# A change to a kernel

A Trainium2 kernel in raw Bass. Each change is traced through the code before it is run; then its result is given, and at the end why.

## The inputs

From the reference program:

~~~python
kernel_name = 'mk_xattn_ffn_d1_seqx_r4_41db5a'
~~~

The reference program's inputs, by name, type and shape:

~~~text
x: float32 [8, 256, 256]
ctx_1024: float32 [8, 120, 256]
mask_SxS2_bk1: bool [256, 120]
mask_BxS2_bf0: bool [8, 120]
L0_xattn_Wq: float32 [256, 256]
L0_xattn_bq: float32 [256]
L0_xattn_Wk: float32 [256, 256]
L0_xattn_bk: float32 [256]
L0_xattn_Wv: float32 [256, 256]
L0_xattn_bv: float32 [256]
L0_xattn_Wo: float32 [256, 256]
L0_xattn_bo: float32 [256]
L0_ffn_router_w: float32 [256, 8]
L0_ffn_router_b: float32 [8]
L0_ffn_expert_w: float32 [8, 256, 256]
L0_ffn_expert_b: float32 [8, 256]
~~~

## The kernel

This version passes the check below. Parts that the changes do not touch are left out, as marked.

~~~python
from contextlib import ExitStack
import concourse.bass as bass
from concourse import mybir
F32 = mybir.dt.float32
F32R = mybir.dt.float32r
BF16 = mybir.dt.bfloat16
U8 = mybir.dt.uint8
U32 = mybir.dt.uint32
I32 = mybir.dt.int32
ALU = mybir.AluOpType
ACT = mybir.ActivationFunctionType
AX_X = mybir.AxisListType.X
P = 128
BIG = float(2 ** 100)
EPS = 1e-5
def xattn_moe_kernel(nc, x, ctx_in, masks_in, pads_in, Wq, Wk, Wv, Wo, bq_bk, bv, bo,
                     router_w, router_b, expert_w, expert_b, out):
    B, T, D = x.shape
    S = 120
    Q = 30
    E = router_w.shape[1]
    H = 16
    DK = D // H
    SCALE = 1.0 / float(DK) ** 0.5
    KC = D // P
    TH = T // P
    G = 4
    NQ = H // G
    NP = TH * 2
    NF = 8
    NT = B * TH
    NJ = S // Q
    FB = (0, 5, B)
    NSP = [(FB[p + 1] - FB[p]) * TH for p in range(2)]
    NBP = [n + E - 1 for n in NSP]
    NB = sum(NBP)
    HR = 20
    CW = D + 4
    C_GATE, C_ID, C_MEAN, C_DEV = D, D + 1, D + 2, D + 3
    NS = max(NSP)
    CAPR = P + NS * P
    U0 = CAPR // P
    es = ExitStack()
    bias_d = nc.dram_tensor("expert_bias_parts", [2, E, D], F32).ap()
    rows_d = [nc.dram_tensor(f"rows_by_expert_{p}", [E * CAPR, CW], F32).ap() for p in range(2)]
    out_rows = out.rearrange("b t d -> (b t) d")
    with es:
        def sb(name, shape, dt=F32):
            return es.enter_context(nc.sbuf_tensor(name, shape, dt))
        def sem(name):
            return es.enter_context(nc.semaphore(name))
# ... lines 52 to 67 left out
        bo_b = sb("bo_b", [P, D])
# ... lines 69 to 74 left out
        xr = sb("xr", [P, NT, CW])
# ... lines 76 to 89 left out
        nm = sb("nm", [P, 2, TH, KC, P], BF16)
# ... lines 91 to 97 left out
        on = sb("on", [P, TH, D])
        oT = sb("oT", [P, KC, T])
        st2 = sb("st2", [P, TH, 6])
        rs2 = sb("rs2", [P, NT])
        nb2 = sb("nb2", [P, NT])
        ve2 = sb("ve2", [P, TH])
        hT = sb("hT", [P, KC, T])
        utri = sb("utri", [P, P], BF16)
        onesb = sb("onesb", [P, P], BF16)
        bo3 = sb("bo3", [P, D], BF16)
        bor = sb("bor", [P, 2, D])
        tri8 = sb("tri8", [P, E, E])
        j128 = sb("j128", [P, E, NS])
        jblk = sb("jblk", [P, NBP[0]])
        jrow = sb("jrow", [P, NBP[0]])
        zer = sb("zer", [P, CW])
        oh = sb("oh", [P, NT, E], BF16)
        cum = sb("cum", [P, NT + 2, E], BF16)
        tot = sb("tot", [P, E])
        cmpn = sb("cmpn", [P, E, NS])
# ... lines 118 to 143 left out
        ps = [es.enter_context(nc.psum_tensor(f"ps{i}", [P, 512], F32)) for i in range(8)]
        TR, PJ, OV = ps[0], ps[1], ps[7]
        SC = ps[2:6]
        RT = ps[6]
        RTk = RT[:, :].rearrange("p (k t) -> p k t", k=KC)
        TRk = TR[:, :].rearrange("p (k t) -> p k t", k=KC)
        PJk = PJ[:, :].rearrange("p (k t) -> p k t", k=KC)
        OVg = OV[:, :].rearrange("p (g t) -> p g t", g=2)
        def tile_row(r):
            return slice(32 * r, 32 * r + 32)
        def keys_of(ap):
            return ap.rearrange("p (j q) -> p j q", j=NJ)[:, :, 0:Q]
        NCONST = 19
        NLATE = 12
        S_ = {}
        def s(name):
            if name not in S_:
                S_[name] = sem(name)
            return S_[name]
        for n in ("d_w0 d_w1 d_w2 d_w3 d_e d_bqk d_mk d_kp d_bv d_bias d_z0 d_z1 d_c0 d_c1 d_sc0 d_sc1 d_ebs d_ebp "
                  "c_pool c_nm c_late c_ebp c_warm c_dve c_va v_bv a_T a_mk a_kbH a_kbL "
                  "g_r1 g_r2 p_xT p_q p_k p_v p_st p_pv p_mx p_T p_ot p_on p_op p_hT p_lg "
                  "v_kp a_xT a_qH a_kH a_exp a_oT a_hT a_hn a_le "
                  "v_ve1 v_xn v_qL v_kL v_va v_mx v_on v_x1 v_ve2 v_nb v_lc v_oh "
                  "a_ov g_bo p_rk v_slot v_be a_eb v_eb p_bT a_bT a_ob p_by v_by "
                  "dve").split() + [f"d_x{b}" for b in range(B)] + [f"d_hb{i}" for i in range(HR)] + [f"d_o{i}" for i in range(HR)]:
            s(n)
        block = es.enter_context(nc.Block())
        ITER = range(-1, B)
        def phase(b):
            return int(b >= FB[1])
        def phase_of_block(j):
            return int(j >= NBP[0])
        def place_in_cum(t):
            return t + phase(t // TH)
        def hidden_bank(b):
            return PJk if B - 3 <= b < B - 1 else TRk
        TURN = [SC[0][:, 0:D], SC[1][:, 0:D]]
        PROD = [SC[2][:, 0:D], SC[3][:, 0:D], OV[:, 0:D]]
        def tiles(b):
            return slice(TH * b, TH * b + TH)
        @block.sync
        def _(sp):
            def load(b):
                sp.dma_start(xr[:, tiles(b), 0:D], x[b].rearrange("(h p) d -> p h d", p=P)).then_inc(s(f"d_x{b}"), 16)
            load(0)
            sp.dma_start(ctxs[:, 0, :, :], ctx_in[:, 0, :, :]).then_inc(s("d_c0"), 16)
            sp.dma_start(bqk[:, :, :], bq_bk).then_inc(s("d_bqk"), 16)
            sp.dma_start(am8[:, :], masks_in).then_inc(s("d_mk"), 16)
            sp.wait_ge(s("c_pool"), 1)
            for r in range(NP):
                sp.dma_start(kp8[32 * r + Q:32 * r + Q + 1, :, :], pads_in).then_inc(s("d_kp"), 16)
            load(1)
            sp.dma_start(bv_b[:, :], bv.partition_broadcast(P)).then_inc(s("d_bv"), 16)
            sp.dma_start(rb_b[:, :], router_b.partition_broadcast(P)).then_inc(s("d_bias"), 16)
            sp.dma_start(eb[:, :], expert_b).then_inc(s("d_bias"), 16)
            sp.dma_start(r_nat[:, :, :], router_w.rearrange("(k p) e -> p k e", p=P)).then_inc(s("d_bias"), 16)
            for n in range(3):
                sp.dma_start(bo_b[32 * n:32 * n + 1, :], bo.rearrange("(o d) -> o d", o=1)).then_inc(s("d_bias"), 16)
            sp.wait_ge(s("d_w2"), 16)
            for b in range(2, B):
                load(b)
            for k in range(KC):
                sp.dma_start(ew[:, k, :, :], expert_w.rearrange("e (k p) d -> k p e d", p=P)[k]).then_inc(s("d_e"), 16)
            sp.wait_ge(s("c_dve"), 2)
            zeros = zer[:, :].unsqueeze(1).to_broadcast([P, E, CW])
            sp.dma_start(rows_d[0].rearrange("(e r) d -> r e d", e=E)[0:P], zeros).then_inc(s("d_z0"), 16)
            sp.wait_ge(s("a_eb"), 1)
            sp.wait_ge(s("v_eb"), 1)
            sp.dma_start(bias_d.rearrange("n e d -> e n d"), ebs[:, :, :].bitcast(F32)).then_inc(s("d_ebs"), 16)
            sp.wait_ge(s("d_ebs"), 16)
            sp.wait_ge(s("c_ebp"), 2 + E // 2)
            for n in range(2):
                sp.dma_start(ebp[n:n + 1, :, :].bitcast(F32), bias_d[n:n + 1]).then_inc(s("d_ebp"), 16)
            sp.dma_start(rows_d[1].rearrange("(e r) d -> r e d", e=E)[0:P], zeros).then_inc(s("d_z1"), 16)
            rows = {}
            def load_addresses(p, n):
                some = range(n, min(n + 4, NBP[p]))
                _, values = nc.values_load_multi_w_load_instructions(
                    ra[0:1, p, some.start:some.stop], (mybir.EngineType.SP,), min_val=0, max_val=E * CAPR - P,
                    skip_runtime_bounds_check_because="a block starts at most CAPR - P rows into its expert's range")
                rows.update(zip(some, values))
            def load_block(j):
                p = phase_of_block(j)
                n = j - NBP[0] * p
                if n % 4 == 0 and n:
                    load_addresses(p, n)
                if j >= HR:
                    sp.wait_ge(s(f"d_o{j % HR}"), 16 * (j // HR))
                sp.dma_start(hb[:, j % HR, :], rows_d[p][bass.ds(rows[n], P), :]).then_inc(s(f"d_hb{j % HR}"), 16)
            for p in range(2):
                sp.wait_ge(s("v_be"), 2 * p + 1)
                load_addresses(p, 0)
                sp.wait_ge(s(f"d_z{p}"), 16)
                sp.wait_ge(s(f"d_sc{p}"), 16 * NSP[p])
                for j in range(NBP[p]):
                    load_block(NBP[0] * p + j)
            for i in range(HR):
                sp.wait_ge(s(f"d_o{i}"), 16 * len([j for j in range(NB) if j % HR == i]))
        @block.gpsimd
        def _(pool):
# ... lines 245 to 263 left out
                               base=DK - 1, pattern=[[DK, 8]], channel_multiplier=-1).then_inc(c, 1)
            for kb in (kbH, kbL):
                pool.memset(kb[:, :, :, :, :].rearrange("p n k e (j q) -> p (n k e j) q", j=NJ)[:, :, Q:32].bitcast(F32),
                            0.0).then_inc(c, 1)
            pool.affine_select(out=identb[:, :], in_=identb[:, :], compare_op=ALU.not_equal, fill=1.0,
                               base=0, pattern=[[-1, P]], channel_multiplier=1).then_inc(c, 1)
            for e in range(2):
                pool.tensor_copy(keys_of(msel[:, e, :]),
                                 idq[:, e:e + 1].unsqueeze(2).to_broadcast([P, NJ, Q])).then_inc(c, 1)
            pool.memset(nm[:, :, :, :, :], 0.0).then_inc(s("c_nm"), 1)
            def late_constants():
                n = s("c_late")
                pool.iota(iota8[:, :], pattern=[[1, E]], base=0, channel_multiplier=0,
                          allow_small_or_imprecise_dtypes=True).then_inc(n, 1)
                pool.memset(utri[:, :], 1.0).then_inc(n, 1)
                pool.memset(tri8[:, :, :], 1.0).then_inc(n, 1)
                pool.memset(onesb[:, :], 1.0).then_inc(n, 1)
                pool.iota(j128[:, :, :], pattern=[[CAPR, E], [P, NS]], base=P, channel_multiplier=0,
                          allow_small_or_imprecise_dtypes=True).then_inc(n, 1)
                pool.iota(jrow[:, :], pattern=[[P, NBP[0]]], base=0, channel_multiplier=0,
                          allow_small_or_imprecise_dtypes=True).then_inc(n, 1)
                pool.iota(jblk[:, :], pattern=[[1, NBP[0]]], base=0, channel_multiplier=0,
                          allow_small_or_imprecise_dtypes=True).then_inc(n, 1)
                for p in range(2):
                    pool.iota(cum[:, TH * FB[p] + p, :], pattern=[[U0, E]], base=1, channel_multiplier=0,
                              allow_small_or_imprecise_dtypes=True).then_inc(n, 1)
                pool.iota(xr[:, :, C_ID].bitcast(I32), pattern=[[P, NT]], base=0, channel_multiplier=1).then_inc(n, 1)
                pool.wait_ge(n, NLATE - 2)
                pool.affine_select(out=utri[:, :], in_=utri[:, :], compare_op=ALU.is_gt, fill=0.0,
                                   base=0, pattern=[[1, P]], channel_multiplier=-1).then_inc(n, 1)
                pool.affine_select(out=tri8[:, :, :], in_=tri8[:, :, :], compare_op=ALU.is_ge, fill=0.0,
                                   base=0, pattern=[[1, E], [-1, E]], channel_multiplier=0).then_inc(n, 1)
            def bias_operands():
                n = s("c_ebp")
                pool.memset(oner[:, :].bitcast(F32), 0.0).then_inc(n, 1)
                for e in range(0, E, 2):
                    pool.memset(ebp[:, e:e + 2, :].bitcast(F32), 0.0).then_inc(n, 1)
                pool.wait_ge(n, 1)
                pool.memset(oner[0:2, :].bitcast(F32), 1.0).then_inc(n, 1)
            def rsqrt1(b):
                pool.wait_ge(s("v_ve1"), b + 1)
                if b >= 1:
                    pool.wait_ge(s("v_xn"), b)
                pool.tensor_tensor(rs1[:, :], ve1[:, :], mhalf[:, :], ALU.pow).then_inc(s("g_r1"), 1)
            def output_bias():
                n = s("g_bo")
                pool.wait_ge(s("d_bias"), 16 * 6)
                pool.memset(bo3[:, :], 0.0).then_inc(n, 1)
                pool.wait_ge(n, 1)
                pool.tensor_copy(bo3[0:1, :], bo_b[0:1, :]).then_inc(n, 1)
                pool.tensor_copy(bo3[32:33, :], bo_b[32:33, :]).then_inc(n, 1)
                pool.tensor_copy(bo3[64:65, :], bo_b[64:65, :]).then_inc(n, 1)
                pool.wait_ge(n, 4)
                pool.tensor_tensor(bor[32:33, 0, :], bo_b[32:33, :], bo3[32:33, :], ALU.subtract).then_inc(n, 1)
                pool.tensor_tensor(bor[64:65, 0, :], bo_b[64:65, :], bo3[64:65, :], ALU.subtract).then_inc(n, 1)
                pool.wait_ge(n, 6)
                pool.tensor_copy(bo3[32:33, :], bor[32:33, 0, :]).then_inc(n, 1)
                pool.tensor_copy(bo3[64:65, :], bor[64:65, 0, :]).then_inc(n, 1)
                pool.wait_ge(n, 8)
                pool.tensor_tensor(bor[64:65, 1, :], bor[64:65, 0, :], bo3[64:65, :], ALU.subtract).then_inc(n, 1)
                pool.wait_ge(n, 9)
                pool.tensor_copy(bo3[64:65, :], bor[64:65, 1, :]).then_inc(n, 1)
                pool.wait_ge(n, 10)
            def rsqrt2(b):
                pool.wait_ge(s("v_ve2"), b + 1)
                pool.tensor_tensor(rs2[:, tiles(b)], ve2[:, :], mhalf[:, :], ALU.pow).then_inc(s("g_r2"), 1)
            def scatter(b):
                p = phase(b)
                if b == FB[p]:
                    pool.wait_ge(s(f"d_z{p}"), 16)
                    pool.wait_ge(s("c_late"), NLATE)
                pool.wait_ge(s("v_slot"), b + 1)
                for t in range(TH * b, TH * b + TH):
                    pool.indirect_dma_start(rows_d[p], bass.IndirectOffsetOnAxis(ap=slot[:, t:t + 1], axis=0),
                                            xr[:, t, :], None).then_inc(s(f"d_sc{p}"), 16)
            def store_block(j):
                pool.wait_ge(s("v_by"), j + 1)
                pool.indirect_dma_start(out_rows, bass.IndirectOffsetOnAxis(
                    ap=hb[:, j % HR, C_ID:C_ID + 1].bitcast(U32), axis=0), ob[:, j % HR, :], None,
                    bounds_check=B * T - 1, oob_is_err=False).then_inc(s(f"d_o{j % HR}"), 16)
            rsqrt1(0)
            rsqrt1(1)
            for i in ITER:
                A, C = i + 2, i - 1
                if i == -1:
                    late_constants()
                if 0 <= i - 3:
                    scatter(i - 3)
                if A + 1 < B:
                    rsqrt1(A + 1)
                if i == -1:
                    output_bias()
                if i == 1:
                    bias_operands()
                if 0 <= C < B:
                    rsqrt2(C)
            scatter(B - 3)
            store_block(0)
            rsqrt2(B - 1)
            for j in range(1, 4):
                store_block(j)
# ... lines 365 to 369 left out
        RT_LG = RT[:, 256:256 + TH * E].rearrange("p (h e) -> p h e", h=TH)
        RT_RK = RT[:, 272:272 + TH * E].rearrange("p (h e) -> p h e", h=TH)
        RT_TOT = RT[:, 288:288 + E]
        RTb = RT[:, 0:KC * T // 2].bitcast(BF16).rearrange("p (c t) -> p c t", c=KC)
        @block.tensor
        def _(pe):
            def three(out_ap, l, r):
                n = 0
                for k in range(KC):
                    for a, c in ((l[0], r[0]), (l[0], r[1]), (l[1], r[0])):
                        n += 1
                        t = pe.matmul(out_ap, a(k), c(k), start=(n == 1), stop=(n == 3 * KC))
                return t
            def turn4(bank, src):
                for k in range(KC):
                    for h in range(TH):
                        t = pe.transpose(bank[:, k, h * P:(h + 1) * P], src(h, k), identf[:, :])
                return t
            def full(out_ap, l, r):
                for k in range(KC):
                    t = pe.matmul(out_ap, l(k), r(k), start=(k == 0), stop=(k == KC - 1))
                return t
            def a_keys(b):
                if b == 0:
                    pe.wait_ge(s("d_w1"), 16)
                pe.wait_ge(s("d_c1") if b else s("d_c0"), 16)
                for m in range(KC):
                    t = full(TR[:, m * S:(m + 1) * S], lambda k: w_nat[:, 1, k, m * P:(m + 1) * P],
                             lambda k: keys_of(ctxs[:, b, k, :]))
                t.then_inc(s("p_k"), 1)
            def a_values(b):
                if b == 0:
                    pe.wait_ge(s("d_w2"), 16)
                read("v_kL", b)
                full(TR[:, 0:D], lambda k: ctxs[:, b, k, :], lambda k: w_nat[:, 2, k, :]).then_inc(s("p_v"), 1)
            def a_x_turn(b):
                pe.wait_ge(s("v_xn"), b + 1)
                turn4(PJk, lambda h, k: xn[:, h, k * P:(k + 1) * P]).then_inc(s("p_xT"), 1)
            def a_queries(b):
                pe.wait_ge(s("a_xT"), b + 1)
                if b == 0:
                    pe.wait_ge(s("d_w0"), 16)
                for m in range(KC):
                    t = full(PJk[:, m, :], lambda k: w_nat[:, 0, k, m * P:(m + 1) * P], lambda k: xT[:, k, :])
                t.then_inc(s("p_q"), 1)
            def mx(b, h):
                if h == 0:
                    if b == 0:
                        pe.wait_ge(s("a_mk"), 3)
                    pe.wait_ge(s("v_kp"), 1 if b == 0 else 2)
                for j in range(NJ):
                    for r in range(NP):
                        if j == 0 and b >= 1:
                            pe.wait_ge(s("a_exp"), 2 * NP * (b - 1) + NP * h + r + 1)
                        elif j == 0 and h == 1:
                            pe.wait_ge(s("v_mx"), r + 1)
                        pe.matmul(SC[r][:, 0:G * S].rearrange("p (g s) -> p g s", g=G)[:, :, j * Q:(j + 1) * Q],
                                  am[tile_row(r), j, h * P:(h + 1) * P],
                                  idb[tile_row(r), b, j * Q:(j + 1) * Q].unsqueeze(1).to_broadcast([32, G, Q]),
# ... lines 429 to 439 left out
            def turn_max(b):
                pe.wait_ge(s("v_mx"), 2 * NP * (b + 1))
                for c in range(KC):
                    for h in range(TH):
                        t = pe.transpose(RTb[:, c, h * P:(h + 1) * P], nm[:, b % 2, h, c, :], identb[:, :])
                t.then_inc(s("p_T"), 1)
            def st(b, e):
                if e == 0:
                    pe.wait_ge(s("v_mx"), 2 * NP * (b + 1))
                for j in range(NJ):
                    for r in range(NP):
                        if j == 0 and e == 1 and b + 1 < B:
                            pe.wait_ge(s("v_mx"), 2 * NP * (b + 1) + r + 1)
                        elif j == 0 and e == 1:
                            pe.wait_ge(s("a_exp"), 2 * NP * b + r + 1)
                        pe.matmul(SC[r][tile_row(j), :], idq[tile_row(r), :],
                                  am[tile_row(r), j, :].unsqueeze(1).to_broadcast([32, KC, T]), start=True, stop=False)
# ... lines 457 to 462 left out
                for c in range(KC):
                    for n3, (kb, q) in enumerate(((kbH, qH), (kbL, qH), (kbH, qL))):
                        for r in range(NP):
                            t = pe.matmul(SC[r][:, c * T:(c + 1) * T], kb[tile_row(r), b % 3, c, e, :],
                                          q[tile_row(r), b % 3, c, :], start=False, stop=(c == KC - 1 and n3 == 2))
                            if c == KC - 1 and n3 == 2:
                                t.then_inc(s("p_st"), 1)
            def pv(b, g):
                pe.wait_ge(s("a_exp"), 2 * (NQ * b + g) + 2)
                pe.wait_ge(s("v_va"), b + 1)
                if g % 2 == 0 and NQ * b + g:
                    pe.wait_ge(s("a_ov"), 2 * b + g // 2)
                for j in range(G):
                    t = pe.matmul(OVg[32 * j:32 * j + 32, g % 2, :], va[:, b % 3, G * g + j, :, :],
                                  pr[:, 2 * (g % 2) + j // 2, j % 2, :], start=True, stop=True)
                t.then_inc(s("p_pv"), 1)
            def c_out_turn(b):
                pe.wait_ge(s("a_ov"), 2 * b + 2)
                for h, bank in ((1, PJ), (0, TR)):
                    if h == 0:
                        read("v_va", b + 3)
                    else:
                        read("v_x1", b - 1)
                        read("v_qL", b + 2)
                    for g in range(H // G):
                        t = pe.transpose(bank[:, g * P:(g + 1) * P], ou[:, g, h * P:(h + 1) * P], identf[:, :])
                    t.then_inc(s("p_ot"), 1)
            def c_norm_turn(b):
                pe.wait_ge(s("v_on"), TH * (b + 1))
                turn4(TRk, lambda h, k: on[:, h, k * P:(k + 1) * P]).then_inc(s("p_on"), 1)
            def c_project(b):
                pe.wait_ge(s("a_oT"), b + 1)
                if b == 0:
                    pe.wait_ge(s("d_w3"), 16)
                    pe.wait_ge(s("c_late"), NLATE)
                    pe.wait_ge(s("g_bo"), 10)
                for h in range(TH):
                    pe.matmul(PJk[:, h, :], onesb[:, :], bo3[:, :], start=True, stop=False)
                    for k in range(KC):
                        t = pe.matmul(PJk[:, h, :], oT[:, k, h * P:(h + 1) * P], w_nat[:, 3, k, :],
                                      start=False, stop=(k == KC - 1))
                t.then_inc(s("p_op"), 1)
            def c_hidden_turn(b):
                pe.wait_ge(s("a_hn"), b + 1)
                turn4(hidden_bank(b), lambda h, k: xr[:, TH * b + h, k * P:(k + 1) * P]).then_inc(s("p_hT"), 1)
            def c_logits(b):
                pe.wait_ge(s("a_hT"), b + 1)
                if b == 0:
                    pe.wait_ge(s("d_bias"), 16 * 6)
                if b >= 1:
                    pe.wait_ge(s("v_lc"), b)
                    pe.wait_ge(s("v_slot"), b)
                if b == FB[1]:
                    pe.wait_ge(s("v_be"), 2)
                for h in range(TH):
                    t = full(RT_LG[:, h, :], lambda k: hT[:, k, h * P:(h + 1) * P], lambda k: r_nat[:, k, :])
                t.then_inc(s("p_lg"), 1)
            def r_ranks(b):
                pe.wait_ge(s("v_oh"), b + 1)
                if b >= 1:
                    pe.wait_ge(s("v_slot"), b)
                for h in range(TH):
                    t = TH * b + h
                    pe.matmul(RT_RK[:, h, :], utri[:, :], oh[:, t, :], start=True, stop=False)
                    m = pe.matmul(RT_RK[:, h, :], onesb[:, :], cum[:, place_in_cum(t), :], start=False, stop=True)
                if b + 1 in FB:
                    m = pe.matmul(RT_TOT, onesb[:, :], cum[:, place_in_cum(t) + 1, :], start=True, stop=True)
                m.then_inc(s("p_rk"), 1)
            experts = {}
            def block_step(j):
                if j < NB:
                    p = phase_of_block(j)
                    n = j - NBP[0] * p
                    if n == 0:
                        pe.wait_ge(s("v_be"), 2 * p + 2)
                    if n % 4 == 0:
                        some = range(n, min(n + 4, NBP[p]))
# ... lines 540 to 544 left out
                    if j == 0:
                        pe.wait_ge(s("v_mx"), 2 * NP * B)
                        pe.wait_ge(s("a_exp"), 2 * NP * B)
                    if j >= 2:
                        pe.wait_ge(s("a_bT"), j - 1)
                    for k in range(KC):
                        t = pe.transpose(TURN[j % 2][:, k * P:(k + 1) * P],
                                         hb[:, j % HR, k * P:(k + 1) * P], identf[:, :])
                    t.then_inc(s("p_bT"), 1)
                if j >= 2:
                    m = j - 2
                    e = experts.pop(m)
                    pe.wait_ge(s("a_bT"), m + 1)
                    if m == 0:
                        pe.wait_ge(s("d_ebp"), 32)
                        pe.wait_ge(s("c_ebp"), 2 + E // 2)
                        pe.wait_ge(s("d_e"), 16 * KC)
                    if m >= 3:
                        pe.wait_ge(s("v_by"), m - 2)
                    prod = PROD[m % 3].rearrange("p (o d) -> p o d", o=1)
                    pe.matmul(prod, oner[:, :], ebp[:, bass.ds(e, 1), :], start=True, stop=False)
                    for k in range(KC):
                        t = pe.matmul(prod, bT[:, m % 3, k, :], ew[:, k, bass.ds(e, 1), :], start=False, stop=(k == KC - 1))
                    t.then_inc(s("p_by"), 1)
            def read(name, b, per=1):
                if 0 <= b < B:
                    pe.wait_ge(s(name), per * (b + 1))
            def keep_warm(n, bank=SC[3]):
                for _ in range(n):
                    pe.matmul(bank[:, :], warm[:, 0:P], warm[:, :], start=True, stop=True)
# ... lines 575 to 583 left out
            for i in ITER:
                A, M, C, R = i + 2, i + 1, i - 1, i - 2
# ... lines 586 to 683 left out
        def _(act):
            def block_copy(m):
                act.wait_ge(s("p_bT"), m + 1)
                if m >= 3:
                    act.wait_ge(s("p_by"), m - 2)
                act.activation(bT[:, m % 3, :, :], TURN[m % 2], ACT.Copy).then_inc(s("a_bT"), 1)
            def block_residual(m):
                if m >= HR:
                    act.wait_ge(s(f"d_o{m % HR}"), 16 * (m // HR))
                row = hb[:, m % HR, :]
                act.activation(ob[:, m % HR, :], row[:, 0:D], ACT.Identity, scale=row[:, C_DEV:C_DEV + 1],
                               bias=row[:, C_MEAN:C_MEAN + 1]).then_inc(s("a_ob"), 1)
            def block_step(j):
                if j < NB:
                    block_copy(j)
                if j >= 1:
                    block_residual(j - 1)
            def exp(b, e):
                for r in range(NP):
                    act.wait_ge(s("p_st"), 2 * NP * b + NP * e + r + 1)
                    if b or e:
                        act.wait_ge(s("p_pv"), NQ * b + 2 * e - 1 + r // 2)
                    act.activation(pr[:, r, :, :], SC[r][:, :], ACT.Exp, scale=SCALE, bias=kpf[:, b:b + 1]).then_inc(s("a_exp"), 1)
            def out_copy(b, half):
                act.wait_ge(s("p_pv"), 4 * b + 2 * half + 2)
                if b >= 1:
                    act.wait_ge(s("p_ot"), TH * b)
                act.activation(ou[:, 2 * half:2 * half + 2, :], OVg, ACT.Copy).then_inc(s("a_ov"), 1)
            def keys_high(b):
                act.wait_ge(s("p_k"), b + 1)
                if b >= 1:
                    act.wait_ge(s("v_kL"), b)
                    act.wait_ge(s("a_kbH"), b)
                for m in range(KC):
                    act.activation(kH[:, m, :], TR[:, m * S:(m + 1) * S], ACT.Identity,
                                   bias=bqk[:, 1, m:m + 1]).then_inc(s("a_kH"), 1)
            def x_high(b):
                act.wait_ge(s("p_xT"), b + 1)
                if b >= 1:
                    act.wait_ge(s("p_q"), b)
                act.activation(xT[:, :, :], PJ[:, :], ACT.Copy).then_inc(s("a_xT"), 1)
            def queries_high(b):
                act.wait_ge(s("p_q"), b + 1)
                for m in range(KC):
                    act.activation(qH[:, b % 3, m, :], PJk[:, m, :], ACT.Identity,
                                   bias=bqk[:, 0, m:m + 1]).then_inc(s("a_qH"), 1)
            def gate_exp(b):
                act.wait_ge(s("v_lc"), b + 1)
                act.activation(le[:, :, :], lc[:, :, :], ACT.Exp).then_inc(s("a_le"), 1)
            def norm_high(b):
                act.wait_ge(s("p_on"), b + 1)
                if b >= 1:
                    act.wait_ge(s("p_op"), b)
                act.activation(oT[:, :, :], TR[:, :], ACT.Copy).then_inc(s("a_oT"), 1)
            def hidden_high(b):
                act.wait_ge(s("p_hT"), b + 1)
                if b >= 1:
                    act.wait_ge(s("p_lg"), b)
                act.activation(hT[:, :, :], hidden_bank(b), ACT.Copy).then_inc(s("a_hT"), 1)
            def max_copy(b):
                act.wait_ge(s("p_T"), b + 1)
                act.activation(tX[:, b % 2, :, :], RTb, ACT.Copy).then_inc(s("a_T"), 1)
            def hidden(b):
                act.wait_ge(s("v_nb"), b + 1)
                for h in range(TH):
                    t = TH * b + h
                    a = act.activation(xr[:, t, 0:D], xr[:, t, 0:D], ACT.Identity, scale=rs2[:, t:t + 1],
                                       bias=nb2[:, t:t + 1])
                a.then_inc(s("a_hn"), 1)
            def masks():
                act.wait_ge(s("d_mk"), 16)
                act.wait_ge(s("c_pool"), 11)
                act.activation(ones_row[:, :], idq[:, Q:Q + 1], ACT.Copy, scale=-BIG).then_inc(s("a_mk"), 1)
                act.activation(kpf[:, :], am8[:, NJ * T:NJ * T + B], ACT.Copy, scale=-BIG).then_inc(s("a_mk"), 1)
                act.wait_ge(s("a_mk"), 2)
                act.activation(am[:, :, :], am8[:, 0:NJ * T].rearrange("p (j t) -> p j t", j=NJ), ACT.Identity, scale=-BIG,
                               bias=ones_row[:, 0:1]).then_inc(s("a_mk"), 1)
            def keys_masked_high(b):
                act.wait_ge(s("a_kH"), KC * (b + 1))
                if b >= 3:
                    act.wait_ge(s("p_st"), 2 * NQ * (b - 2))
                if b == 0:
                    act.wait_ge(s("c_dve"), 4)
                for e in range(2):
                    a = act.activation(kbH[:, b % 3, :, e, :].rearrange("p k (j q) -> p k j q", j=NJ)[:, :, :, 0:Q],
                                       kH[:, :, :].rearrange("p k (j q) -> p k j q", j=NJ).bitcast(F32), ACT.Copy,
                                       scale=ind[:, e:e + 1])
                a.then_inc(s("a_kbH"), 1)
            def keys_masked_low(b):
                act.wait_ge(s("v_kL"), b + 1)
                for e in range(2):
                    a = act.activation(kbL[:, b % 3, :, e, :].rearrange("p k (j q) -> p k j q", j=NJ)[:, :, :, 0:Q],
                                       kL[:, b % 2, :, :].rearrange("p k (j q) -> p k j q", j=NJ), ACT.Copy,
                                       scale=ind[:, e:e + 1])
                a.then_inc(s("a_kbL"), 1)
            def split_expert_bias():
                act.wait_ge(s("d_bias"), 16 * 6)
                act.activation(ebs[:, 0, :], eb[:, :], ACT.Copy).then_inc(s("a_eb"), 1)
            act.dma_start(w_nat[:, 1, :, :], Wk).then_inc(s("d_w1"), 16)
            act.dma_start(w_nat[:, 0, :, :], Wq).then_inc(s("d_w0"), 16)
            act.wait_ge(s("c_warm"), 1)
            act.activation(lc[:, 0, 0:1], warm[:, 0:1], ACT.Exp)
            act.wait_ge(s("d_c0"), 16)
            act.dma_start(w_nat[:, 2, :, :], Wv).then_inc(s("d_w2"), 16)
            act.dma_start(ctxs[:, 1:B, :, :], ctx_in[:, 1:B, :, :]).then_inc(s("d_c1"), 16)
            act.dma_start(w_nat[:, 3, :, :], Wo).then_inc(s("d_w3"), 16)
# ... lines 790 to 796 left out
            for i in ITER:
                A, M, C, R = i + 2, i + 1, i - 1, i - 2
# ... lines 799 to 865 left out
        def _(v):
            cnt = [0]
            def link(ins):
                cnt[0] += 1
                ins.then_inc(s("dve"), 1)
                v.wait_ge(s("dve"), cnt[0])
# ... lines 872 to 876 left out
            def ln_stats(b, stt, mvt, vet, name):
                for h in range(TH):
                    i = v.bn_stats(stt[:, h, :], xr[:, TH * b + h, 0:D])
                link(i)
                for h in range(TH):
                    i = v.bn_aggr(mvt[:, h, :], stt[:, h, :])
                link(i)
                v.tensor_scalar(vet[:, :], mvt[:, :, 1], EPS, None, ALU.add).then_inc(s(name), 1)
            def ln1_stats(b):
                v.wait_ge(s(f"d_x{b}"), 16)
                if b >= 1:
                    v.wait_ge(s("g_r1"), b)
                    v.wait_ge(s("v_xn"), b)
                ln_stats(b, st1, mv1, ve1, "v_ve1")
            def ln1_apply(b):
                v.wait_ge(s("g_r1"), b + 1)
                if b >= 1:
                    v.wait_ge(s("p_xT"), b)
                for h in range(TH):
                    i = v.tensor_scalar(xn[:, h, :], xr[:, TH * b + h, 0:D], mv1[:, h, 0:1], rs1[:, h:h + 1],
                                        ALU.subtract, ALU.mult)
                i.then_inc(s("v_xn"), 1)
            def keys_low(bn):
                v.wait_ge(s("a_kH"), KC * (bn + 1))
                if bn >= 2:
                    v.wait_ge(s("a_kbL"), bn - 1)
                for m in range(KC):
                    i = v.scalar_tensor_tensor(out=kL[:, bn % 2, m, :], in0=TR[:, m * S:(m + 1) * S],
                                               scalar=bqk[:, 1, m:m + 1], in1=kH[:, m, :].bitcast(F32),
                                               op0=ALU.add, op1=ALU.subtract)
                i.then_inc(s("v_kL"), 1)
            def padded_keys(lo, hi):
                v.tensor_tensor(idb[:, lo:hi, :].rearrange("p b (j q) -> p (b j) q", j=NJ),
                                kp8[:, lo:hi, :].rearrange("p b (j q) -> p (b j) q", j=NJ),
                                idq[:, 0:Q].unsqueeze(1).to_broadcast([P, (hi - lo) * NJ, Q]), ALU.add).then_inc(s("v_kp"), 1)
            def keys_of_a_batch():
                v.tensor_reduce(keys_in[:, :], idq[:, 0:Q], AX_X, ALU.add).then_inc(s("c_va"), 1)
                v.wait_ge(s("c_va"), 1)
                v.tensor_copy(va[:, :, :, 1, :].rearrange("p n h d -> p (n h) d"),
                              keys_in[:, 0:1].unsqueeze(2).to_broadcast([P, 3 * H, DK])).then_inc(s("c_va"), 1)
                v.wait_ge(s("d_bv"), 16)
                v.tensor_scalar(bv_b[:, :], bv_b[:, :], keys_in[:, 0:1], None, ALU.mult).then_inc(s("v_bv"), 1)
                v.wait_ge(s("v_bv"), 1)
            def values(bn):
                v.wait_ge(s("p_v"), bn + 1)
                if bn >= 3:
                    v.wait_ge(s("p_pv"), NQ * (bn - 2))
                v.tensor_tensor(va[:, bn % 3, :, 0, :], TR[:, 0:D].rearrange("p (h d) -> p h d", h=H),
                                bv_b[:, :].rearrange("p (h d) -> p h d", h=H), ALU.add).then_inc(s("v_va"), 1)
            def empty_rows(b):
                v.wait_ge(s("v_mx"), 2 * NP * (b + 1))
                link(v.tensor_scalar(mg[:, :], nm[:, b % 2, :, 0, 0], BIG / 2, None, ALU.is_lt))
                link(v.reciprocal(mr[:, :], mg[:, :]))
                link(v.tensor_tensor(nanf[:, b % 2, :], mg[:, :], mr[:, :], ALU.mult))
            def queries_low(bn):
                pn = bn % 3
                v.wait_ge(s("a_qH"), KC * (bn + 1))
                if bn >= 3:
                    v.wait_ge(s("p_st"), 2 * NQ * (bn - 2))
                for m in range(KC):
                    i = v.scalar_tensor_tensor(out=qL[:, pn, m, :], in0=PJk[:, m, :], scalar=bqk[:, 0, m:m + 1],
                                               in1=qH[:, pn, m, :].bitcast(F32), op0=ALU.add, op1=ALU.subtract)
                i.then_inc(s("v_qL"), 1)
            def route_logits(b):
# ... lines 941 to 946 left out
                v.tensor_tensor(lc[:, :, :], lg[:, :, :], mx8[:, :, 0:1].to_broadcast([P, TH, E]),
                                ALU.subtract).then_inc(s("v_lc"), 1)
                for h in range(TH):
                    i = v.max_index(ix8[:, h, :], mx8[:, h, :], lg[:, h, :])
# ... lines 951 to 966 left out
            def slots(b):
                v.wait_ge(s("p_rk"), b + 1)
                link(v.tensor_tensor(rk[:, :, :], RT_RK, oh[:, tiles(b), :], ALU.mult))
                v.tensor_reduce(slot[:, tiles(b)], rk[:, :, :], AX_X, ALU.max).then_inc(s("v_slot"), 1)
            def block_counts(p):
                if p == 0:
                    v.wait_ge(s("a_T"), B)
                link(v.tensor_copy(tot[:, :], RT_TOT))
                link(v.tensor_tensor(cmpn[:, :, :], tot[:, :].unsqueeze(2).to_broadcast([P, E, NS]), j128[:, :, :], ALU.is_gt))
                link(v.tensor_reduce(nblk[:, :], cmpn[:, :, :], AX_X, ALU.add))
                link(v.tensor_tensor(trin[:, :, :], tri8[:, :, :], nblk[:, :].unsqueeze(1).to_broadcast([P, E, E]), ALU.mult))
                link(v.tensor_reduce(endb[:, :], trin[:, :, :], AX_X, ALU.add))
            def block_rows(p):
# ... lines 980 to 988 left out
                link(v.tensor_tensor(pl, pl, mn, ALU.mult))
                v.tensor_reduce(ra[:, p, 0:n], pl, AX_X, ALU.max).then_inc(s("v_be"), 1)
            def block_experts(p):
                n = NBP[p]
                link(v.tensor_reduce(bef[:, 0:n], done[:, 0:n, 1:E + 1], AX_X, ALU.add))
                v.tensor_scalar(be[:, p, 0:n], bef[:, 0:n], float(E - 1), None, ALU.min).then_inc(s("v_be"), 1)
            def maxima(b, h):
                if h == 0 and b == 0:
                    v.wait_ge(s("c_nm"), 1)
                if h == 0 and b >= 2:
                    v.wait_ge(s("p_T"), b - 1)
                for r in range(NP):
                    v.wait_ge(s("p_mx"), 2 * NP * b + NP * h + r + 1)
                    v.tensor_reduce(nm[:, b % 2, h, :, 32 * r:32 * r + 2],
                                    SC[r][:, 0:G * S].rearrange("p (c e s) -> p c e s", c=KC, e=2),
                                    AX_X, ALU.max, negate=True).then_inc(s("v_mx"), 1)
            def normalise(b):
                if b >= 1:
                    v.wait_ge(s("p_on"), b)
                o4 = [bank[:, :].rearrange("p (n z d) -> p n z d", n=H, z=2) for bank in (TR, PJ)]
                for n, h in enumerate((1, 0)):
                    v.wait_ge(s("p_ot"), TH * b + n + 1)
                    link(v.reciprocal(rd[:, h, :], o4[h][:, :, 1, 0]))
                    v.scalar_tensor_tensor(out=on[:, h, :].rearrange("p (n d) -> p n d", n=H), in0=o4[h][:, :, 0, :],
                                           scalar=nanf[:, b % 2, h:h + 1],
                                           in1=rd[:, h, :].unsqueeze(2).to_broadcast([P, H, DK]),
                                           op0=ALU.mult, op1=ALU.mult).then_inc(s("v_on"), 1)
            def residual(b):
                v.wait_ge(s("p_op"), b + 1)
                v.tensor_tensor(xr[:, tiles(b), 0:D], xr[:, tiles(b), 0:D], PJk, ALU.add).then_inc(s("v_x1"), 1)
                v.wait_ge(s("v_x1"), b + 1)
                if b >= 1:
                    v.wait_ge(s("v_nb"), b)
                ln_stats(b, st2, xr[:, tiles(b), C_MEAN:C_MEAN + 2], ve2, "v_ve2")
            def hidden_offset(b):
                v.wait_ge(s("g_r2"), b + 1)
                v.tensor_tensor(xr[:, tiles(b), C_DEV], ve2[:, :], rs2[:, tiles(b)], ALU.mult)
                v.scalar_tensor_tensor(out=nb2[:, tiles(b)], in0=xr[:, tiles(b), C_MEAN], scalar=-1.0, in1=rs2[:, tiles(b)],
                                       op0=ALU.mult, op1=ALU.mult).then_inc(s("v_nb"), 1)
            def block_out(m):
                v.wait_ge(s("p_by"), m + 1)
                v.wait_ge(s("a_ob"), m + 1)
                v.scalar_tensor_tensor(out=ob[:, m % HR, :], in0=PROD[m % 3], scalar=hb[:, m % HR, C_GATE:C_GATE + 1],
                                       in1=ob[:, m % HR, :], op0=ALU.mult, op1=ALU.add).then_inc(s("v_by"), 1)
            def block_step(j):
                if j >= 2:
                    block_out(j - 2)
            ln1_stats(0)
            v.wait_ge(s("c_pool"), NCONST)
            v.tensor_reduce(ind[:, :], ind8[:, :].rearrange("p (r e) -> p e r", e=2), AX_X, ALU.add).then_inc(s("c_dve"), 1)
            ln1_apply(0)
            v.wait_ge(s("d_bqk"), 16)
            keys_low(0)
            v.wait_ge(s("d_kp"), 16 * NP)
            padded_keys(0, 2)
            ln1_stats(1)
            queries_low(0)
            keys_of_a_batch()
            values(0)
            ln1_apply(1)
            for i in ITER:
                A, M, C, R = i + 2, i + 1, i - 1, i - 2
                isA, isM, isS, isC, isR = (0 <= n < B for n in (A, M, i, C, R))
                for f in range(NF):
                    if f == 0:
                        if i == -1:
                            maxima(M, 0)
# ... lines 1056 to 1067 left out
                            block_rows(0)
                            block_experts(0)
                    if f == 2:
                        if isM and i >= 0:
                            maxima(M, 0)
                    if f == 4:
                        if i == -1:
                            maxima(M, 1)
                            values(A)
                        if i == -1:
                            padded_keys(2, B)
                        if A + 1 < B:
                            ln1_stats(A + 1)
                    if f == 5:
                        if isR and i < B - 1:
                            if R == 0:
                                v.wait_ge(s("c_late"), NLATE)
                            route_logits(R)
                        if A + 1 < B:
                            ln1_apply(A + 1)
# ... lines 1088 to 1094 left out
                    if f == 7:
                        if isR and i < B - 1:
                            route_choice(R)
                        if isC:
                            residual(C)
                        if i == B - 1:
                            route_logits(R)
                        if A + 1 < B:
                            keys_low(A + 1)
                        if isM:
                            empty_rows(M)
                        if i == 0:
                            v.wait_ge(s("a_eb"), 1)
                            v.tensor_tensor(ebs[:, 1, :], eb[:, :], ebs[:, 0, :].bitcast(F32),
                                            ALU.subtract).then_inc(s("v_eb"), 1)
            normalise(B - 1)
            hidden_offset(B - 2)
            route_choice(B - 3)
            slots(B - 3)
            block_step(2)
            residual(B - 1)
            block_step(3)
# ... lines 1117 to 1137 left out
_OUTS = [((8, 256, 256), 'float32')]
def _tiles(a):
    return a.reshape(a.shape[0] // P, P, -1).transpose(1, 0, 2)
def _layouts(np, inputs):
    i = {n.replace("L0_xattn_", "").replace("L0_ffn_", ""): np.asarray(a) for n, a in inputs.items()}
    D, H = i["Wq"].shape[0], 16
    DK = D // H
# ... lines 1145 to 1147 left out
    B, S = ctx.shape[1:]
    NJ, Q = 4, 30
    ctx = ctx.reshape(D // P, P, B, NJ, Q).transpose(1, 2, 0, 3, 4)
    ctx = np.concatenate([ctx, np.zeros_like(ctx[..., 0:2])], -1).reshape(P, B, D // P, P)
    T = i["mask_SxS2_bk1"].shape[0]
# ... lines 1153 to 1162 left out
def kernel(**inputs):
# ... lines 1164 to 1169 left out
    for name, a in _layouts(_np, inputs).items():
        a = _np.ascontiguousarray(a)
        arrays[f"in_{name}_dram"] = a
        args.append(nc.dram_tensor(f"in_{name}_dram", a.shape, _mybir.dt.from_np(a.dtype), kind="ExternalInput").ap())
    for i, (shape, dtype) in enumerate(_OUTS):
        dt = _mybir.dt.from_np(_np.dtype(dtype))
        args.append(nc.dram_tensor(f"out_{i}_dram", shape, dt, kind="ExternalOutput").ap())
# ... lines 1177 to 1180 left out
~~~

## The check

Each version is built for the chip and then run in the instruction-level simulator with its race detector on. The run must end, and the outputs must be finite and agree with the reference within bounds. A version can fail by a data race, a semaphore race, a deadlock, NaN or inf, wrong values, a read of memory that it has not written, or a refusal by the build. The simulator fills memory that was never written with NaN and refuses most reads of bytes that still belong to an earlier tile. The race detector takes semaphore waits and drains, with what follows from them, as order. Queue order serves between TensorE's matmuls and transposes, except in the row-tile case below; on another engine it does not order a compute instruction's write after an earlier compute instruction's read, whatever the distance. It also counts as data races, when nothing orders them, two engines on one PSUM bank and 32-partition quadrant, reads included; two matmuls from different row tiles of one tiling mode into one bank and quadrant; and two Pool instructions in which different Q7 cores both read or both write the same 16 partitions, the cores being counted from each operand's start partition. A wait on an engine's compute instruction covers its earlier compute instructions. Most reads of SBUF or PSUM bytes last written under another tensor's name are refused, padding included.

## Change 1, to the kernel above

~~~diff
--- before.py
+++ after.py
@@ -104,8 +104,6 @@
         hT = sb("hT", [P, KC, T])
         utri = sb("utri", [P, P], BF16)
         onesb = sb("onesb", [P, P], BF16)
-        bo3 = sb("bo3", [P, D], BF16)
-        bor = sb("bor", [P, 2, D])
         tri8 = sb("tri8", [P, E, E])
         j128 = sb("j128", [P, E, NS])
         jblk = sb("jblk", [P, NBP[0]])
@@ -165,7 +163,7 @@
                   "g_r1 g_r2 p_xT p_q p_k p_v p_st p_pv p_mx p_T p_ot p_on p_op p_hT p_lg "
                   "v_kp a_xT a_qH a_kH a_exp a_oT a_hT a_hn a_le "
                   "v_ve1 v_xn v_qL v_kL v_va v_mx v_on v_x1 v_ve2 v_nb v_lc v_oh "
-                  "a_ov g_bo p_rk v_slot v_be a_eb v_eb p_bT a_bT a_ob p_by v_by "
+                  "a_ov v_bo p_rk v_slot v_be a_eb v_eb p_bT a_bT a_ob p_by v_by "
                   "dve").split() + [f"d_x{b}" for b in range(B)] + [f"d_hb{i}" for i in range(HR)] + [f"d_o{i}" for i in range(HR)]:
             s(n)
         block = es.enter_context(nc.Block())
@@ -190,16 +188,15 @@
             sp.dma_start(ctxs[:, 0, :, :], ctx_in[:, 0, :, :]).then_inc(s("d_c0"), 16)
             sp.dma_start(bqk[:, :, :], bq_bk).then_inc(s("d_bqk"), 16)
             sp.dma_start(am8[:, :], masks_in).then_inc(s("d_mk"), 16)
+            load(1)
             sp.wait_ge(s("c_pool"), 1)
             for r in range(NP):
                 sp.dma_start(kp8[32 * r + Q:32 * r + Q + 1, :, :], pads_in).then_inc(s("d_kp"), 16)
-            load(1)
             sp.dma_start(bv_b[:, :], bv.partition_broadcast(P)).then_inc(s("d_bv"), 16)
             sp.dma_start(rb_b[:, :], router_b.partition_broadcast(P)).then_inc(s("d_bias"), 16)
             sp.dma_start(eb[:, :], expert_b).then_inc(s("d_bias"), 16)
             sp.dma_start(r_nat[:, :, :], router_w.rearrange("(k p) e -> p k e", p=P)).then_inc(s("d_bias"), 16)
-            for n in range(3):
-                sp.dma_start(bo_b[32 * n:32 * n + 1, :], bo.rearrange("(o d) -> o d", o=1)).then_inc(s("d_bias"), 16)
+            sp.dma_start(bo_b[:, :], bo.partition_broadcast(P)).then_inc(s("d_bias"), 16)
             sp.wait_ge(s("d_w2"), 16)
             for b in range(2, B):
                 load(b)
@@ -270,7 +267,6 @@
             for e in range(2):
                 pool.tensor_copy(keys_of(msel[:, e, :]),
                                  idq[:, e:e + 1].unsqueeze(2).to_broadcast([P, NJ, Q])).then_inc(c, 1)
-            pool.memset(nm[:, :, :, :, :], 0.0).then_inc(s("c_nm"), 1)
             def late_constants():
                 n = s("c_late")
                 pool.iota(iota8[:, :], pattern=[[1, E]], base=0, channel_multiplier=0,
@@ -305,25 +301,6 @@
                 if b >= 1:
                     pool.wait_ge(s("v_xn"), b)
                 pool.tensor_tensor(rs1[:, :], ve1[:, :], mhalf[:, :], ALU.pow).then_inc(s("g_r1"), 1)
-            def output_bias():
-                n = s("g_bo")
-                pool.wait_ge(s("d_bias"), 16 * 6)
-                pool.memset(bo3[:, :], 0.0).then_inc(n, 1)
-                pool.wait_ge(n, 1)
-                pool.tensor_copy(bo3[0:1, :], bo_b[0:1, :]).then_inc(n, 1)
-                pool.tensor_copy(bo3[32:33, :], bo_b[32:33, :]).then_inc(n, 1)
-                pool.tensor_copy(bo3[64:65, :], bo_b[64:65, :]).then_inc(n, 1)
-                pool.wait_ge(n, 4)
-                pool.tensor_tensor(bor[32:33, 0, :], bo_b[32:33, :], bo3[32:33, :], ALU.subtract).then_inc(n, 1)
-                pool.tensor_tensor(bor[64:65, 0, :], bo_b[64:65, :], bo3[64:65, :], ALU.subtract).then_inc(n, 1)
-                pool.wait_ge(n, 6)
-                pool.tensor_copy(bo3[32:33, :], bor[32:33, 0, :]).then_inc(n, 1)
-                pool.tensor_copy(bo3[64:65, :], bor[64:65, 0, :]).then_inc(n, 1)
-                pool.wait_ge(n, 8)
-                pool.tensor_tensor(bor[64:65, 1, :], bor[64:65, 0, :], bo3[64:65, :], ALU.subtract).then_inc(n, 1)
-                pool.wait_ge(n, 9)
-                pool.tensor_copy(bo3[64:65, :], bor[64:65, 1, :]).then_inc(n, 1)
-                pool.wait_ge(n, 10)
             def rsqrt2(b):
                 pool.wait_ge(s("v_ve2"), b + 1)
                 pool.tensor_tensor(rs2[:, tiles(b)], ve2[:, :], mhalf[:, :], ALU.pow).then_inc(s("g_r2"), 1)
@@ -342,17 +319,17 @@
                     ap=hb[:, j % HR, C_ID:C_ID + 1].bitcast(U32), axis=0), ob[:, j % HR, :], None,
                     bounds_check=B * T - 1, oob_is_err=False).then_inc(s(f"d_o{j % HR}"), 16)
             rsqrt1(0)
+            pool.memset(nm[:, :, :, :, :], 0.0).then_inc(s("c_nm"), 1)
             rsqrt1(1)
             for i in ITER:
                 A, C = i + 2, i - 1
                 if i == -1:
                     late_constants()
-                if 0 <= i - 3:
-                    scatter(i - 3)
                 if A + 1 < B:
                     rsqrt1(A + 1)
-                if i == -1:
-                    output_bias()
+                if 0 <= i - 3:
+                    pool.wait_ge(s("p_st"), 2 * NP * (i + 1))
+                    scatter(i - 3)
                 if i == 1:
                     bias_operands()
                 if 0 <= C < B:
@@ -416,7 +393,7 @@
                 if h == 0:
                     if b == 0:
                         pe.wait_ge(s("a_mk"), 3)
-                    pe.wait_ge(s("v_kp"), 1 if b == 0 else 2)
+                    pe.wait_ge(s("v_kp"), 1 if b < 2 else 2)
                 for j in range(NJ):
                     for r in range(NP):
                         if j == 0 and b >= 1:
@@ -494,13 +471,10 @@
                 pe.wait_ge(s("a_oT"), b + 1)
                 if b == 0:
                     pe.wait_ge(s("d_w3"), 16)
-                    pe.wait_ge(s("c_late"), NLATE)
-                    pe.wait_ge(s("g_bo"), 10)
                 for h in range(TH):
-                    pe.matmul(PJk[:, h, :], onesb[:, :], bo3[:, :], start=True, stop=False)
                     for k in range(KC):
                         t = pe.matmul(PJk[:, h, :], oT[:, k, h * P:(h + 1) * P], w_nat[:, 3, k, :],
-                                      start=False, stop=(k == KC - 1))
+                                      start=(k == 0), stop=(k == KC - 1))
                 t.then_inc(s("p_op"), 1)
             def c_hidden_turn(b):
                 pe.wait_ge(s("a_hn"), b + 1)
@@ -508,7 +482,7 @@
             def c_logits(b):
                 pe.wait_ge(s("a_hT"), b + 1)
                 if b == 0:
-                    pe.wait_ge(s("d_bias"), 16 * 6)
+                    pe.wait_ge(s("d_bias"), 16 * 4)
                 if b >= 1:
                     pe.wait_ge(s("v_lc"), b)
                     pe.wait_ge(s("v_slot"), b)
@@ -519,6 +493,8 @@
                 t.then_inc(s("p_lg"), 1)
             def r_ranks(b):
                 pe.wait_ge(s("v_oh"), b + 1)
+                if b == 0:
+                    pe.wait_ge(s("c_late"), NLATE)
                 if b >= 1:
                     pe.wait_ge(s("v_slot"), b)
                 for h in range(TH):
@@ -777,7 +753,7 @@
                                        scale=ind[:, e:e + 1])
                 a.then_inc(s("a_kbL"), 1)
             def split_expert_bias():
-                act.wait_ge(s("d_bias"), 16 * 6)
+                act.wait_ge(s("d_bias"), 16 * 4)
                 act.activation(ebs[:, 0, :], eb[:, :], ACT.Copy).then_inc(s("a_eb"), 1)
             act.dma_start(w_nat[:, 1, :, :], Wk).then_inc(s("d_w1"), 16)
             act.dma_start(w_nat[:, 0, :, :], Wq).then_inc(s("d_w0"), 16)
@@ -896,6 +872,12 @@
                     i = v.tensor_scalar(xn[:, h, :], xr[:, TH * b + h, 0:D], mv1[:, h, 0:1], rs1[:, h:h + 1],
                                         ALU.subtract, ALU.mult)
                 i.then_inc(s("v_xn"), 1)
+            def output_bias(b):
+                if b == 0:
+                    v.wait_ge(s("d_bias"), 16 * 4)
+                v.wait_ge(s("v_xn"), b + 1)
+                v.tensor_tensor(xr[:, tiles(b), 0:D], xr[:, tiles(b), 0:D],
+                                bo_b[:, :].unsqueeze(1).to_broadcast([P, TH, D]), ALU.add).then_inc(s("v_bo"), 1)
             def keys_low(bn):
                 v.wait_ge(s("a_kH"), KC * (bn + 1))
                 if bn >= 2:
@@ -1015,6 +997,7 @@
                                            op0=ALU.mult, op1=ALU.mult).then_inc(s("v_on"), 1)
             def residual(b):
                 v.wait_ge(s("p_op"), b + 1)
+                v.wait_ge(s("v_bo"), b + 1)
                 v.tensor_tensor(xr[:, tiles(b), 0:D], xr[:, tiles(b), 0:D], PJk, ALU.add).then_inc(s("v_x1"), 1)
                 v.wait_ge(s("v_x1"), b + 1)
                 if b >= 1:
@@ -1039,11 +1022,11 @@
             ln1_apply(0)
             v.wait_ge(s("d_bqk"), 16)
             keys_low(0)
+            ln1_stats(1)
             v.wait_ge(s("d_kp"), 16 * NP)
             padded_keys(0, 2)
-            ln1_stats(1)
+            keys_of_a_batch()
             queries_low(0)
-            keys_of_a_batch()
             values(0)
             ln1_apply(1)
             for i in ITER:
@@ -1074,8 +1057,8 @@
                         if i == -1:
                             maxima(M, 1)
                             values(A)
-                        if i == -1:
-                            padded_keys(2, B)
+                        if isS:
+                            output_bias(i)
                         if A + 1 < B:
                             ln1_stats(A + 1)
                     if f == 5:
@@ -1104,6 +1087,7 @@
                         if isM:
                             empty_rows(M)
                         if i == 0:
+                            padded_keys(2, B)
                             v.wait_ge(s("a_eb"), 1)
                             v.tensor_tensor(ebs[:, 1, :], eb[:, :], ebs[:, 0, :].bitcast(F32),
                                             ALU.subtract).then_inc(s("v_eb"), 1)
~~~

### Trace

1. Hunks in order.
 - Buffers `bo3` and `bor` go; semaphore `g_bo` becomes `v_bo`.
 - SP: `load(1)` precedes the `c_pool` wait; three one-row `bo_b` loads become one broadcast onto all of `bo_b` (`d_bias` now 4 DMAs).
 - Pool: the `nm` memset moves between `rsqrt1(0)` and `rsqrt1(1)`; `output_bias` goes; `scatter(i-3)` moves after `rsqrt1(A + 1)` and gains a `p_st` wait.
 - PE: `mx` waits `v_kp` 1 for b < 2; `c_project` loses the bias matmul and two waits; `c_logits` waits 64; `r_ranks(0)` waits `c_late`.
 - ACT: `split_expert_bias` waits 64.
 - Vector: a new `output_bias(b)` adds `bo_b` into `xr`; `residual` waits `v_bo`; the preamble is reordered; `padded_keys(2, B)` moves to i = 0, f = 7.

2. Removed names. Do printed uses of `bo3`, `bor` or `g_bo` remain? The readers were Pool `output_bias` and `c_project`, and both uses are deleted. `onesb` remains and is still used by `r_ranks`. SBUF use falls by 512 + 2048 bytes per partition.

3. `d_bias` count. The increments are `rb_b`, `eb`, `r_nat` and `bo_b`: 4 × 16 = 64. The printed waits are in `c_logits`, `split_expert_bias` and `output_bias`, all at 64, the full total. No partial count is used, so the Trainium skill's warning that a shared DMA count can be filled by another transfer does not bite. Vector reads `rb_b` in `route_logits`, which is partly left out; any wait there is not seen. `bo_b` is [P, D], and `bo.partition_broadcast(P)` has the form already used for `bv_b`, so all 128 partitions are written before Vector reads them.

4. `output_bias(b)`. It runs at f = 4 for i = 0..7 with `output_bias(i)`. Are the reads of the original `xr` finished? `ln1_apply(0)` and `ln1_apply(1)` come before the loop, and `ln1_apply(2)` is at i = -1, f = 5. At i = 0 `v_xn` already has at least 3 increments issued, and the wait is for 1. At i = 4 batch 4 was applied at i = 1; at i = 7 batch 7 was applied at i = 4. `v.wait_ge(s("v_xn"), b + 1)` orders this write after the normalisation reads, and after the statistics reads before them on the same engine. The load is ordered through `d_x{b}`, waited in `ln1_stats`. Operands are SBUF [P, 2, 256] fp32, with a step-0 broadcast as one input, and all start at partition 0, so there is no quadrant mismatch.

5. The consumer. `residual(b)` runs at i = b + 1, f = 7, and for 7 after the loop. `v.wait_ge(s("v_bo"), b + 1)` comes before it reads and rewrites `xr`. Increments of `v_bo` come in order 0..7 on Vector, so the read after write is closed by a semaphore. Pool's iota writes column `C_ID`, outside 0:D, so there is no shared byte. The sum is now (x + bo) + projection in fp32, where before the bias came from three bf16 pieces: finite and equal to rounding.

6. `c_project` flags. For each h, k = 0 now has `start=True` and k = 1 has `start=False`. Both h share bank PJ and its quadrants. Does h = 1's start damage h = 0? The Trainium skill says `first_mm` clears bits but not data over the bank; h = 0's group has closed, so its sums stay. The `c_late` wait removed here covered `onesb`, `utri` and `cum` for PE. `r_ranks(0)` now waits 12 before the first printed use. NLATE recounts as 7 + 2 + 1 + 2 = 12. The `g_bo` wait covered `bo3` besides earlier Pool constants; `oner` and `ebp` have their own `c_ebp` wait in PE's `block_step`.

7. `nm` memset. Who touches `nm` first? `maxima(0, 0)` waits `c_nm` 1; `turn_max` and `empty_rows` wait `v_mx`, which follows. Is there a cycle? Pool `rsqrt1(0)` needs `v_ve1` 1, from Vector's first call. Then the memset, then `rsqrt1(1)` needs `v_ve1` 2 and `v_xn` 1. Vector reaches `maxima` after `ln1_apply(1)`, which needs `g_r1` 2. The chain runs forward only. The `mhalf` read keeps the ordering it had relative to the constants, since `c_nm` was never waited by Pool in the printed code; the lines that write `mhalf` are left out.

8. Vector preamble. `ln1_stats(1)` waits `d_x1`, `g_r1` 1 and `v_xn` 1, so `ve1` and `mv1` are free; all are produced without Vector's later work. `load(1)` being earlier only helps. `keys_of_a_batch` before `queries_low(0)` needs `d_bv`, which SP issues after `c_pool` 1 and before its `d_w2` wait. PE's `v_qL` readers merely wait longer. No loop appears.

9. `padded_keys(2, B)`. `mx(0)` and `mx(1)` read `idb[:, 0:2]`, written by the first call, `v_kp` 1. `mx(2)` waits 2. Vector consumes it in `maxima(2, 0)` at i = 1, f = 2, and the second call is at i = 0, f = 7, earlier on Vector. Before it Vector needs `keys_low(3)` (`a_kH`) and `v_mx` 16 for `empty_rows(1)`. Could PE issue `mx(2)` before `a_keys(3)`? PE's loop is left out, so this is not established either way; Vector's own order places the `mx(2)` consumer after `keys_low(3)`. Writes to batches 2..7 are disjoint from concurrent reads of 0 and 1.

10. `scatter` with `p_st`. TH = 2, NP = 4. Each `st(b, e)` gives 4 increments, so 8 per batch. At i = 3: wait 32, `st(3)` finished, then `scatter(0)`. At i = 5: 48. At i = 7: 64, exactly the total of 8 batches. Can `st(i, 1)` need something later on Pool? For i < 7 it needs `v_mx` of `maxima(i + 1, 0)`, at Vector f = 2; that needs `mx`, which needs `exp(i, 0)`. For i = 7 it needs `a_exp` of `exp(7, 0)`. None needs `scatter(i - 3)` or `rsqrt2(i - 1)`.

11. Reverse dependence on the delayed Pool work. `ln1_apply(i + 3)` at f = 5 needs `rsqrt1(i + 3)`, now ahead of the new wait. `rsqrt2(i - 1)` needs `residual(i - 1)` at f = 7 anyway; the post-loop `hidden_offset(B - 2)` shows its consumer in the next iteration. `scatter(4)` at i = 7 feeds SP's phase-0 loads; PE's block 0 waits all `a_exp` 64, after every `st`, so 64 is reached without blocks. The indirect source `xr` has no later writer, and `v_slot` is still waited.

12. Weighing. The riskiest new access is the in-place write of `xr` by `output_bias`, closed by `v.wait_ge(s("v_xn"), b + 1)` before and `v.wait_ge(s("v_bo"), b + 1)` after. The remaining doubt is the unseen PE order around `mx(2)` and any unseen `d_bias` wait. No printed line leads to a fault, so a pass is expected, with a deadlock the likeliest alternative.

Verdict before the run: it passes the check (chance of passing: 86 in 100).

### Result

The version passed the check.

## Why change 1 passed

A near version deadlocked:

~~~text
DeadlockException: Deadlock detected!
simulate(): machine quiescent with 10 timeline(s) still parked — deadlock:
  Core 0: DVE waits for PE, PE waits for DVE.
  Core 0: DVE is stuck at I-4160 (TensorReduce, kernel.py:1002): p_mx (Sem138) is 8 and must be >= 9. PE I-845 (Matmult, kernel.py:435) would add 1, but comes 22 instructions after I-819, where PE is stuck; 55 more instructions would add to it.
  Core 0: PE is stuck at I-819 (EventSemaphore, just before kernel.py:426): v_kp (Sem145) is 1 and must be >= 2. DVE I-4203 (TensorTensor, kernel.py:909) would add 1, but comes 25 instructions after I-4160, where DVE is stuck.
[cut]
~~~

From that version to this one (the hunks that bear on the fault; 12 others are left out):

~~~diff
--- before.py
+++ after.py
@@ -417,5 +394,5 @@
                     if b == 0:
                         pe.wait_ge(s("a_mk"), 3)
-                    pe.wait_ge(s("v_kp"), 1 if b == 0 else 2)
+                    pe.wait_ge(s("v_kp"), 1 if b < 2 else 2)
                 for j in range(NJ):
                     for r in range(NP):
~~~

A place easily broken is the delay of `padded_keys(2, B)`, the second and last increment of `v_kp`, to i = 0, f = 7 on Vector. `maxima(1, 0)` stands earlier on that queue, at i = 0, f = 2. PE must therefore start `mx(1, 0)` on the first increment alone, and `pe.wait_ge(s("v_kp"), 1 if b < 2 else 2)` allows it. The weaker wait is sound because `mx` for batch b reads `idb[tile_row(r), b, ...]`, and `padded_keys(0, 2)` has written batches 0 and 1.

The near version had `1 if b == 0 else 2`. Vector parked with `p_mx` at 8, needing 9, which is 2·4·1 + 4·0 + 0 + 1: `maxima(1, 0)`, r = 0. PE parked with `v_kp` at 1, needing 2, and the message puts the supplying TensorTensor 25 instructions after Vector's parked one. PE's next `p_mx` increment came 22 instructions after its own wait, so the cycle was closed.

For b = 2 this cycle does not arise: `maxima(2, 0)` comes at i = 1, after the second call.

The deciding rule, from code and message: an engine parked on a wait runs none of its later instructions, so a wait must not need an increment that stands behind its own consumer.

On a chip. No chip run of this version is shown, and a pass in the simulator leaves that open.

The trace in hindsight. The forecast was right. Step 9 decided it: "`mx(0)` and `mx(1)` read `idb[:, 0:2]`, written by the first call, `v_kp` 1", with the second call placed at i = 0, f = 7. It did not say that a count of 2 for batch 1 would deadlock against `maxima(1, 0)`. Step 9 left PE's order around `mx(2)` open, because PE's loop is left out, and steps 3 and 12 left unseen `d_bias` waits open; the pass settles both for the simulator. Step 7 rested on left-out lines for the writer of `mhalf`.

To carry over. When a producer that increments in parts is moved later on its queue, check for each waiter which part it reads, and that its count does not need an increment standing behind that waiter's own consumer on the producer's queue.
